# Two stacked residual recurrent layers, an LSTM then a gated unit

A Trainium2 kernel in raw Bass, and a series of changes to it. Each change is traced through the code, then its result is given.

The kernel runs 128 time steps with 128 features on partitions and 32 batch columns, in an unrolled first body of 16 steps, a hardware loop over such bodies and a last body. TensorE sums both layers' gate inputs in PSUM banks (`fo`, `ig`, `a1`), projects the next group of 8 steps ahead into the other bank of each pair, and multiplies split-precision weights by split states. ScalarE applies the sigmoids and tanhs, VectorE forms the cell with a scan, the hidden states and the residual sums, GpSimd prepares the identity, the lower layer-1 weight parts and the initial layer-1 state, and the sync queue moves `x` in and the output out. Counting semaphores such as `f_summed`, `cell_ready`, `low_ready`, `a1_summed` and `u_low_ready` order the engines step by step. Layer 1 trails layer 0 by one step on TensorE and ScalarE and by two on VectorE.

## The reference

~~~python
import numpy as np
import jax
import jax.numpy as jnp
def _softmax(x, axis=-1):
    return jax.nn.softmax(x, axis=axis)
def _gelu(x):
    return jax.nn.gelu(x, approximate=True)
def _silu(x):
    return jax.nn.silu(x)
def _sigmoid(x):
    return jax.nn.sigmoid(x)
def _layernorm(x, axis=-1, eps=1e-05):
    m = jnp.mean(x, axis=axis, keepdims=True)
    v = jnp.var(x, axis=axis, keepdims=True)
    return (x - m) / jnp.sqrt(v + eps)
def _scatter_add(tgt, idx, src, axis=0):
    return tgt.at[idx].add(src)
def _segment_sum(src, seg, n):
    return jax.ops.segment_sum(src, seg, n)
kernel_name = 'mk_cond_resid_d2_seqx_r8_c2f0b0'
def setup_inputs(seed: int=0):
    np.random.seed(seed)
    _w = jnp.asarray
    def _rec_inputs():
        import jax
        import jax.numpy as jnp
        _rk = jax.random.key(seed)
        x = -0.000125 + 0.9999 * jax.random.normal(jax.random.fold_in(_rk, 1), (32, 128, 128), jnp.float32)
        _lenS = 128 - jax.random.randint(jax.random.fold_in(_rk, 7), (32,), 0, max(1, 128 // 4) + 1, jnp.int32)
        _lenS2 = 128 - jax.random.randint(jax.random.fold_in(_rk, 8), (32,), 0, max(1, 128 // 4) + 1, jnp.int32)
        cond_1024 = -0.00493535 + 1.00056 * jax.random.normal(jax.random.fold_in(_rk, 11), (32, 128), jnp.float32)
        return (x, cond_1024)
    x, cond_1024 = _rec_inputs()
    def _L0_cond_setup():
        import jax, jax.numpy as jnp
        import numpy as np
        import math
        N, T, D, H = (64, 64, 128, 128)
        key = jax.random.key(seed)
        k1, k2, k3, k4 = jax.random.split(key, 4)
        x = jax.random.normal(k1, (N, T, D), dtype=jnp.float32)
        h0 = jax.random.normal(k2, (N, H), dtype=jnp.float32)
        Wx = jax.random.normal(k3, (D, 4 * H), dtype=jnp.float32) / math.sqrt(D)
        Wh = jax.random.normal(k4, (H, 4 * H), dtype=jnp.float32) / math.sqrt(H)
        b = jnp.zeros((4 * H,), dtype=jnp.float32)
        return {'x': x, 'h0': h0, 'Wx': Wx, 'Wh': Wh, 'b': b}
    _L0_cond_all = _L0_cond_setup()
    _L0_cond_in = {k: v for k, v in _L0_cond_all.items() if k in ('Wx', 'Wh', 'b')}
    del _L0_cond_all
    def _L1_cond_setup():
        import jax, jax.numpy as jnp
        from jax import lax
        import numpy as np
        B, T, U = (64, 64, 128)
        key = jax.random.key(seed)
        k1, k2, k3 = jax.random.split(key, 3)
        x = jax.random.normal(k1, (B, T, U), dtype=jnp.float32)
        h0 = jax.random.normal(k2, (B, U), dtype=jnp.float32)
        limit = float(np.sqrt(6.0 / (2 * U + 2 * U)))
        weight = jax.random.uniform(k3, (2 * U, 2 * U), minval=-limit, maxval=limit, dtype=jnp.float32)
        bias = jnp.zeros((2 * U,), dtype=jnp.float32)
        return {'x': x, 'h0': h0, 'weight': weight, 'bias': bias}
    _L1_cond_all = _L1_cond_setup()
    _L1_cond_in = {k: v for k, v in _L1_cond_all.items() if k in ('weight', 'bias')}
    del _L1_cond_all
    return {'x': x, 'cond_1024': cond_1024, 'L0_cond_Wx': _L0_cond_in['Wx'], 'L0_cond_Wh': _L0_cond_in['Wh'], 'L0_cond_b': _L0_cond_in['b'], 'L1_cond_weight': _L1_cond_in['weight'], 'L1_cond_bias': _L1_cond_in['bias']}
def reference(x, cond_1024, L0_cond_Wx, L0_cond_Wh, L0_cond_b, L1_cond_weight, L1_cond_bias):
    import jax
    import jax.numpy as jnp
    def _L0_cond_ref(x, h0, Wx, Wh, b):
        import jax, jax.numpy as jnp
        import numpy as np
        import math
        N, T, D, H = (64, 64, 128, 128)
        Hdim = h0.shape[1]
        xW = jnp.einsum('ntd,dg->ntg', x, Wx) + b
        def step(carry, xw_t):
            prev_h, prev_c = carry
            a = xw_t + prev_h @ Wh
            i = jax.nn.sigmoid(a[:, :Hdim])
            f = jax.nn.sigmoid(a[:, Hdim:2 * Hdim])
            o = jax.nn.sigmoid(a[:, 2 * Hdim:3 * Hdim])
            g = jnp.tanh(a[:, 3 * Hdim:])
            next_c = f * prev_c + i * g
            next_h = o * jnp.tanh(next_c)
            return ((next_h, next_c), next_h)
        c0 = jnp.zeros_like(h0)
        _, hs = jax.lax.scan(step, (h0, c0), jnp.swapaxes(xW, 0, 1))
        return jnp.swapaxes(hs, 0, 1)
    def _L1_cond_ref(x, h0, weight, bias):
        import jax, jax.numpy as jnp
        from jax import lax
        import numpy as np
        B, T, U = (64, 64, 128)
        units = h0.shape[-1]
        def step(h, xt):
            cell_inputs = jnp.concatenate([xt, h], axis=-1)
            m = cell_inputs @ weight + bias
            g_act = m[:, :units]
            c_act = m[:, units:]
            c = jnp.tanh(c_act)
            g = jax.nn.sigmoid(g_act + 1.0)
            h_new = g * h + (1.0 - g) * c
            return (h_new, h_new)
        xs = jnp.swapaxes(x, 0, 1)
        _, ys = lax.scan(step, h0, xs)
        return jnp.swapaxes(ys, 0, 1)
    x = x + _L0_cond_ref(x, cond_1024, L0_cond_Wx, L0_cond_Wh, L0_cond_b)
    x = x + _L1_cond_ref(x, cond_1024, L1_cond_weight, L1_cond_bias)
    return x
_drawn_inputs = setup_inputs
def setup_inputs(seed=0):
    import zlib
    import numpy as np
    out = dict(_drawn_inputs(seed))
    spreads = {'L0_cond_b': (0.0, 0.1), 'L1_cond_bias': (0.0, 0.1)}
    factors = {}
    for name, (base, spread) in spreads.items():
        noise = np.random.default_rng([zlib.crc32(name.encode()), seed]).standard_normal(out[name].shape)
        drawn = base * np.exp(spread * noise) if base else spread * noise
        out[name] = jnp.asarray(drawn.astype(out[name].dtype))
    for name, factor in factors.items():
        out[name] = (out[name] * factor).astype(out[name].dtype)
    return out
~~~

## The kernel

This version passes the check below.

~~~python
import concourse.bass as bass
from concourse import mybir
from contextlib import ExitStack
F32 = mybir.dt.float32
F16 = mybir.dt.float16
BF16 = mybir.dt.bfloat16
ALU = mybir.AluOpType
ACT = mybir.ActivationFunctionType
P = 128
N = 32
T = 128
GS = 8
HS = GS // 2
GROUPS = T // GS
HALVES = T // HS
BODY = 2 * GS
SLOTS = BODY // HS
RING = 8
PARTS = 4
QUADRANT = 32
ONE_ROW = 3 * QUADRANT
GATE_I, GATE_F, GATE_O, GATE_G = range(4)
NG = 4
LIFT = 2048.0
def two_layer_recurrence(nc, xt, h_first, wx, wh, b, w1, out_t):
    xt_g = xt.rearrange("d (g c) -> g d c", g=GROUPS)
    xt_h = xt.rearrange("d (g c) -> g d c", g=HALVES)
    out_h = out_t.rearrange("d (g c) -> g d c", g=HALVES)
    ctx = ExitStack()
    with ctx:
        def sb(name, shape, dt=F32):
            return ctx.enter_context(nc.sbuf_tensor(name, shape, dt))
        def bank(name):
            return ctx.enter_context(nc.psum_tensor(name, [P, 512], F32))
        def sem(name):
            return ctx.enter_context(nc.semaphore(name))
        wx_s = sb("wx_s", [P, NG * P])
        wh_raw = sb("wh_raw", [P, NG * P])
        wh_rest = sb("wh_rest", [P, NG * P])
        wh_part = sb("wh_part", [P, 3, NG * P], BF16)
        w1_raw = sb("w1_raw", [P, 2, 2 * P])
        w1x_gate = sb("w1x_gate", [P, P])
        w1x_rest = sb("w1x_rest", [P, 2 * P])
        w1x_part = sb("w1x_part", [P, 3, 2 * P], BF16)
        w1h_rest = sb("w1h_rest", [P, 2 * P])
        w1h_part = sb("w1h_part", [P, 3, 2 * P], BF16)
        bias_rows = sb("bias_rows", [NG + 2, P])
        bias_rest = sb("bias_rest", [NG + 2, P])
        bias_lhs = sb("bias_lhs", [P, P], BF16)
        pick_sum = sb("pick_sum", [P, NG + 2])
        pick = sb("pick", [P, NG + 2], BF16)
        ident = sb("ident", [P, P])
        blank = sb("blank", [P, SLOTS])
        xT = sb("xT", [P, 2, GS * N])
        condT = sb("condT", [P, N])
        hT = sb("hT", [P, RING, N])
        h_high = sb("h_high", [P, PARTS, N], F16)
        h_low = sb("h_low", [P, PARTS, N], F16)
        scan_mul = sb("scan_mul", [P, N, 2])
        scan_add = sb("scan_add", [P, N, 2])
        cell = sb("cell", [P, N, 2])
        out_gate = sb("out_gate", [P, N])
        acts1 = sb("acts1", [P, 4, RING, N])
        pair1 = sb("pair1", [P, 2, N])
        u_rest = sb("u_rest", [P, 2, N])
        u_low = sb("u_low", [P, 2, N], BF16)
        x_add = sb("x_add", [P, SLOTS, HS * N])
        x1T = sb("x1T", [P, RING, N])
        outT = sb("outT", [P, SLOTS, HS * N])
        fo = [bank(f"fo_{i}") for i in range(2)]
        ig = [bank(f"ig_{i}") for i in range(2)]
        late_bank = bank("late_bank")
        forget, tanh_c = late_bank[:, 0:N], late_bank[:, N:2 * N]
        a1 = [bank(f"a1_{i}") for i in range(2)]
        x_in = [sem(f"x_in{i}") for i in range(2)]
        x_add_in = [sem(f"x_add_in{i}") for i in range(SLOTS)]
        cond_in, wx_in, wh_in, w1_in, b_in = sem("cond_in"), sem("wx_in"), sem("wh_in"), sem("w1_in"), sem("b_in")
        out_free = [sem(f"out_free{i}") for i in range(SLOTS)]
        ident_zero, ident_ready = sem("ident_zero"), sem("ident_ready")
        pick_step, pick_ready, bias_ready = sem("pick_step"), sem("pick_ready"), sem("bias_ready")
        blank_ready, cell_zero = sem("blank_ready"), sem("cell_zero")
        wh_split, w1_high, w1_split = sem("wh_split"), sem("w1_high"), sem("w1_split")
        x_projected = sem("x_projected")
        f_summed, g_summed, o_summed = sem("f_summed"), sem("g_summed"), sem("o_summed")
        f_ready, tanh_c_ready, cell_ready = sem("f_ready"), sem("tanh_c_ready"), sem("cell_ready")
        scan_in_ready = sem("scan_in_ready")
        high_ready, h_ready, low_ready = sem("high_ready"), sem("h_ready"), sem("low_ready")
        a1_summed, acts1_ready = sem("a1_summed"), sem("acts1_ready")
        pair1_ready = sem("pair1_ready")
        u_ready, u_rest_ready, u_low_ready = sem("u_ready"), sem("u_rest_ready"), sem("u_low_ready")
        x1_ready, out_ready = sem("x1_ready"), sem("out_ready")
        block = ctx.enter_context(nc.Block())
        def upper(ap):
            return ap.bitcast(BF16).rearrange("p (n two) -> p n two", two=2)[:, :, 1]
        def u_of(j):
            return acts1[:, 2, j % RING, :]
        def gate_bank(q, c):
            both = fo if q in (GATE_F, GATE_O) else ig
            first = q in (GATE_F, GATE_I)
            return both[c][:, 0:GS * N] if first else both[c][:, GS * N:2 * GS * N]
        def gate_step(q, j):
            k = j % GS
            return gate_bank(q, j // GS % 2)[:, k * N:(k + 1) * N]
        def a1_step(j):
            o = (j % GS) * 2 * N
            return a1[j // GS % 2][:, o:o + 2 * N]
        def schedule(eng, body):
            body(0, True, False)
            with eng.Fori(BODY, T - BODY, BODY) as s0:
                body(s0, False, False)
            body(T - BODY, False, True)
        @block.gpsimd
        def _(pool):
            nc.gpsimd.memset(ident[:, :], 0.0).then_inc(ident_zero, 1)
            pool.wait_ge(ident_zero, 1)
            nc.gpsimd.affine_select(out=ident[:, :], in_=ident[:, :], compare_op=ALU.not_equal, fill=1.0,
                                    base=0, pattern=[[-1, P]], channel_multiplier=1).then_inc(ident_ready, 1)
            pool.wait_ge(cond_in, 16)
            nc.gpsimd.tensor_scalar(u_of(RING - 1), condT[:, :], 2.0, None, ALU.mult).then_inc(u_ready, 1)
            pool.wait_ge(u_ready, 1)
            nc.gpsimd.tensor_tensor(u_rest[:, 1, :], u_of(RING - 1), upper(u_of(RING - 1)),
                                    ALU.subtract).then_inc(u_rest_ready, 1)
            pool.wait_ge(u_rest_ready, 1)
            nc.gpsimd.tensor_tensor(u_low[:, 1, :], u_rest[:, 1, :], upper(u_rest[:, 1, :]),
                                    ALU.subtract).then_inc(u_low_ready, 1)
            pool.wait_ge(w1_high, 1)
            nc.gpsimd.tensor_tensor(w1x_rest[:, :], w1x_rest[:, :], w1x_part[:, 0, :],
                                    ALU.subtract).then_inc(w1_split, 1)
            pool.wait_ge(w1_split, 1)
            nc.gpsimd.tensor_copy(w1x_part[:, 1, :], w1x_rest[:, :]).then_inc(w1_split, 1)
            pool.wait_ge(w1_split, 2)
            nc.gpsimd.tensor_tensor(w1x_part[:, 2, :], w1x_rest[:, :], w1x_part[:, 1, :],
                                    ALU.subtract).then_inc(w1_split, 1)
            pool.wait_ge(w1_high, 2)
            nc.gpsimd.tensor_tensor(w1h_rest[:, :], w1h_rest[:, :], w1h_part[:, 0, :],
                                    ALU.subtract).then_inc(w1_split, 1)
            pool.wait_ge(w1_split, 4)
            nc.gpsimd.tensor_copy(w1h_part[:, 1, :], w1h_rest[:, :]).then_inc(w1_split, 1)
            pool.wait_ge(w1_split, 5)
            nc.gpsimd.tensor_tensor(w1h_part[:, 2, :], w1h_rest[:, :], w1h_part[:, 1, :],
                                    ALU.subtract).then_inc(w1_split, 1)
        @block.sync
        def _(sp):
            def load_x(g, slot):
                sp.dma_start(xT[:, slot, :], xt_g[g]).then_inc(x_in[slot], 16)
            def load_add(h, slot):
                sp.dma_start(x_add[:, slot, :], xt_h[h]).then_inc(x_add_in[slot], 16)
            def store(h, slot):
                sp.wait_ge(out_ready, h + 1)
                sp.dma_start(out_h[h], outT[:, slot, :]).then_inc(out_free[slot], 16)
            load_x(0, 0)
            sp.dma_start(wx_s[:, :], wx).then_inc(wx_in, 16)
            sp.dma_start(w1_raw[:, :, :], w1.rearrange("(h k) n -> k h n", h=2)).then_inc(w1_in, 16)
            load_x(1, 1)
            for slot in range(SLOTS):
                load_add(slot, slot)
            sp.wait_ge(x_projected, 1)
            load_x(2, 0)
            def groups(g0, last):
                for c in range(2):
                    g = g0 + c
                    for half in range(2):
                        h, slot = 2 * g + half, 2 * c + half
                        if not last:
                            sp.wait_ge(x1_ready, h + 1)
                            load_add(h + SLOTS, slot)
                        if half == 0 and not (last or (last is None and c == 1)):
                            sp.wait_ge(x_projected, g + 2)
                            load_x(g + 3, 1 - c)
                        store(h, slot)
            groups(0, False)
            with sp.Fori(1, GROUPS // 2 - 2) as b0:
                groups(b0 * 2, False)
            groups(GROUPS - 4, None)
            groups(GROUPS - 2, True)
            for slot in range(SLOTS):
                sp.wait_ge(out_free[slot], 16 * (1 + HALVES // SLOTS))
        @block.tensor
        def _(pe):
            def project0(q, c, start):
                nc.tensor.matmul(gate_bank(q, c), wx_s[:, q * P:(q + 1) * P], xT[:, c, :],
                                 start=start, stop=False, skip_group_check=True)
            def project1(q, c):
                weights = w1x_gate[:, :] if q == 0 else w1_raw[:, 0, P:2 * P]
                return nc.tensor.matmul(a1[c][:, :].rearrange("p (t g n) -> p t g n", t=GS, g=2)[:, :, q, :],
                                        weights, xT[:, c, :].rearrange("p (t n) -> p t n", t=GS),
                                        start=q == 0, stop=False, skip_group_check=True)
            def bias0(qs, c):
                both, step = (fo, GATE_O - GATE_F) if qs == (GATE_F, GATE_O) else (ig, GATE_G - GATE_I)
                to = both[c][:, :].rearrange("p (q n) -> p q n", q=2)
                row = pick[:, qs[0]:qs[1] + 1:step].unsqueeze(2).to_broadcast([P, 2, GS * N])
                nc.tensor.matmul(to, bias_lhs[:, :], row, start=False, stop=False, skip_group_check=True)
            def bias1(c):
                nc.tensor.matmul(a1[c][:, :].rearrange("p (t g n) -> p t g n", t=GS, g=2), bias_lhs[:, :],
                                 pick[:, NG:NG + 2].unsqueeze(1).unsqueeze(3).to_broadcast([P, GS, 2, N]),
                                 start=False, stop=False, skip_group_check=True)
            def first_state(q, done=None):
                mm = nc.tensor.matmul(gate_step(q, 0), wh_raw[:, q * P:(q + 1) * P], condT[:, :],
                                      start=False, stop=True, skip_group_check=True)
                if done is not None:
                    mm.then_inc(done, 1)
            def high(q, j):
                for w in range(3):
                    nc.tensor.matmul(gate_step(q, j), wh_part[:, w, q * P:(q + 1) * P], h_high[:, (j - 1) % PARTS, :],
                                     start=False, stop=False, skip_group_check=True)
            def low(q, j, done=None):
                for w in range(2):
                    mm = nc.tensor.matmul(gate_step(q, j), wh_part[:, w, q * P:(q + 1) * P],
                                          h_low[:, (j - 1) % PARTS, :], start=False, stop=w == 1,
                                          skip_group_check=True)
                if done is not None:
                    mm.then_inc(done, 1)
            def layer1_input(j):
                for q in range(2):
                    to = a1_step(j)[:, q * N:(q + 1) * N]
                    for w in range(3):
                        nc.tensor.matmul(to, w1x_part[:, w, q * P:(q + 1) * P], h_high[:, j % PARTS, :],
                                         start=False, stop=False, skip_group_check=True)
                    for w in range(2):
                        nc.tensor.matmul(to, w1x_part[:, w, q * P:(q + 1) * P], h_low[:, j % PARTS, :],
                                         start=False, stop=False, skip_group_check=True)
            def layer1_state(j, parts, moving):
                for q in range(2):
                    for w in range(parts):
                        mm = nc.tensor.matmul(a1_step(j)[:, q * N:(q + 1) * N], w1h_part[:, w, q * P:(q + 1) * P],
                                              moving, start=False, stop=parts == 1, skip_group_check=True)
                return mm
            def layer1_high(r, j):
                pe.wait_ge(u_ready, r + 1)
                layer1_state(j, 3, upper(u_of(j - 1)))
            def layer1_rest(r, j):
                pe.wait_ge(u_rest_ready, r + 1)
                layer1_state(j, 2, upper(u_rest[:, (j - 1) % 2, :]))
            def layer1_low(r, j):
                pe.wait_ge(u_low_ready, r + 1)
                layer1_state(j, 1, u_low[:, (j - 1) % 2, :]).then_inc(a1_summed, 1)
            pe.wait_ge(x_in[0], 16)
            pe.wait_ge(wx_in, 16)
            for q in (GATE_F, GATE_I, GATE_G, GATE_O):
                project0(q, 0, q in (GATE_F, GATE_I))
            pe.wait_ge(pick_ready, 1)
            pe.wait_ge(bias_ready, 1)
            for qs in ((GATE_F, GATE_O), (GATE_I, GATE_G)):
                bias0(qs, 0)
            pe.wait_ge(wh_in, 16)
            pe.wait_ge(cond_in, 16)
            def body(s0, first, last):
                for j in range(BODY):
                    s, m, k = s0 + j, j // GS, j % GS
                    other = (m + 1) % 2
                    more = not (last and m == 1)
                    r, l = s - 1, (j - 1) % BODY
                    if first and j == 0:
                        first_state(GATE_F, f_summed)
                        first_state(GATE_I)
                        first_state(GATE_G, g_summed)
                        pe.wait_ge(f_ready, 1)
                        first_state(GATE_O, o_summed)
                        pe.wait_ge(w1_high, 1)
                        project1(0, 0)
                        project1(1, 0).then_inc(x_projected, 1)
                        bias1(0)
                    else:
                        if first and j == 1:
                            pe.wait_ge(wh_split, 4)
                        pe.wait_ge(high_ready, s)
                        for q in (GATE_F, GATE_I, GATE_G, GATE_O):
                            high(q, j)
                        pe.wait_ge(low_ready, s)
                        low(GATE_F, j, f_summed)
                        low(GATE_I, j)
                        low(GATE_G, j, g_summed)
                        if first and j == 1:
                            pe.wait_ge(w1_split, 6)
                        else:
                            pe.wait_ge(acts1_ready, s - 1)
                        layer1_input(l)
                        layer1_high(r, l)
                        pe.wait_ge(f_ready, s + 1)
                        low(GATE_O, j, o_summed)
                        layer1_rest(r, l)
                    if more:
                        if k == 0:
                            pe.wait_ge(x_in[other], s0 + 16 * m + 16)
                            project0(GATE_F, other, True)
                        if k == 1:
                            project0(GATE_O, other, False)
                        if k == 2:
                            project0(GATE_I, other, True)
                        if k == 3:
                            project0(GATE_G, other, False)
                        if k == 4:
                            project1(0, other)
                        if k == 5:
                            project1(1, other).then_inc(x_projected, 1)
                        if k == 6:
                            bias0((GATE_F, GATE_O), other)
                        if k == 7:
                            bias0((GATE_I, GATE_G), other)
                            bias1(other)
                    if not (first and j == 0):
                        layer1_low(r, l)
            schedule(pe, body)
            pe.wait_ge(acts1_ready, T - 1)
            pe.wait_ge(low_ready, T)
            layer1_input(BODY - 1)
            layer1_high(T - 1, BODY - 1)
            layer1_rest(T - 1, BODY - 1)
            layer1_low(T - 1, BODY - 1)
        @block.scalar
        def _(act):
            act.dma_start(bias_rows[:, :], b).then_inc(b_in, 16)
            act.dma_start(wh_raw[:, :], wh).then_inc(wh_in, 16)
            act.dma_start(condT[:, :], h_first).then_inc(cond_in, 16)
            act.wait_ge(blank_ready, SLOTS)
            nc.scalar.activation(blank[:, 0:1], blank[:, 0:1], ACT.Sigmoid)
            act.wait_ge(w1_in, 16)
            nc.scalar.activation(w1x_gate[:, :], w1_raw[:, 0, 0:P], ACT.Copy, scale=0.5)
            nc.scalar.activation(w1x_rest[:, 0:P], w1_raw[:, 0, 0:P], ACT.Copy, scale=0.5 / LIFT)
            nc.scalar.activation(w1x_rest[:, P:2 * P], w1_raw[:, 0, P:2 * P], ACT.Copy, scale=1.0 / LIFT)
            nc.scalar.activation(w1x_part[:, 0, 0:P], w1_raw[:, 0, 0:P], ACT.Copy, scale=0.5 / LIFT)
            nc.scalar.activation(w1x_part[:, 0, P:2 * P], w1_raw[:, 0, P:2 * P], ACT.Copy,
                                 scale=1.0 / LIFT).then_inc(w1_high, 1)
            nc.scalar.activation(w1h_rest[:, 0:P], w1_raw[:, 1, 0:P], ACT.Copy, scale=0.25)
            nc.scalar.activation(w1h_rest[:, P:2 * P], w1_raw[:, 1, P:2 * P], ACT.Copy, scale=0.5)
            nc.scalar.activation(w1h_part[:, 0, 0:P], w1_raw[:, 1, 0:P], ACT.Copy, scale=0.25)
            nc.scalar.activation(w1h_part[:, 0, P:2 * P], w1_raw[:, 1, P:2 * P], ACT.Copy,
                                 scale=0.5).then_inc(w1_high, 1)
            def gates(s, j):
                act.wait_ge(f_summed, s + 1)
                nc.scalar.activation(forget[:, :], gate_step(GATE_F, j), ACT.Sigmoid).then_inc(f_ready, 1)
                act.wait_ge(g_summed, s + 1)
                nc.scalar.activation(scan_mul[:, :, 1], gate_step(GATE_I, j), ACT.Sigmoid)
                nc.scalar.activation(scan_add[:, :, 0], gate_step(GATE_G, j), ACT.Tanh).then_inc(scan_in_ready, 1)
                act.wait_ge(o_summed, s + 1)
                nc.scalar.activation(out_gate[:, :], gate_step(GATE_O, j), ACT.Sigmoid)
            def state(s):
                act.wait_ge(cell_ready, s + 1)
                nc.scalar.activation(tanh_c[:, :], cell[:, :, 1], ACT.Tanh).then_inc(tanh_c_ready, 1)
            def layer1(r, j):
                i = (j - 1) % RING
                act.wait_ge(a1_summed, r + 1)
                nc.scalar.activation(acts1[:, 0:4:3, i, :], a1_step(j).rearrange("p (g n) -> p g n", g=2), ACT.Tanh)
                nc.scalar.activation(acts1[:, 1, i, :], a1_step(j)[:, 0:N], ACT.Tanh,
                                     scale=-1.0).then_inc(acts1_ready, 1)
            def body(s0, first, last):
                for j in range(BODY):
                    s = s0 + j
                    gates(s, j)
                    state(s)
                    if not (first and j == 0):
                        layer1(s - 1, (j - 1) % BODY)
            schedule(act, body)
            layer1(T - 1, BODY - 1)
        @block.vector
        def _(dve):
            steps = [0]
            def then(ins):
                steps[0] += 1
                ins.then_inc(pick_step, 1)
                dve.wait_ge(pick_step, steps[0])
            for slot in range(SLOTS):
                nc.vector.memset(blank[:, slot:slot + 1], 0.0).then_inc(blank_ready, 1)
            nc.vector.memset(scan_mul[:, :, :].rearrange("p n two -> p (n two)"), 0.0).then_inc(out_free[0], 16)
            nc.vector.memset(scan_add[:, :, :].rearrange("p n two -> p (n two)"), 0.0).then_inc(out_free[1], 16)
            nc.vector.memset(cell[:, :, :].rearrange("p n two -> p (n two)"), 0.0).then_inc(cell_zero, 1)
            nc.vector.memset(forget[:, :], 0.0).then_inc(out_free[2], 16)
            then(nc.vector.memset(bias_lhs[:, :], 0.0))
            nc.vector.memset(bias_lhs[ONE_ROW:P, :], 1.0).then_inc(out_free[3], 16)
            dve.wait_ge(ident_ready, 1)
            then(nc.vector.tensor_tensor(pick_sum[:, :], ident[:, 0:NG + 2], ident[:, QUADRANT:QUADRANT + NG + 2],
                                         ALU.add))
            then(nc.vector.tensor_tensor(pick_sum[:, :], pick_sum[:, :],
                                         ident[:, 2 * QUADRANT:2 * QUADRANT + NG + 2], ALU.add))
            then(nc.vector.tensor_tensor(pick_sum[:, NG:NG + 1], pick_sum[:, NG:NG + 1],
                                         ident[:, ONE_ROW:ONE_ROW + 1], ALU.add))
            nc.vector.tensor_copy(pick[:, 0:NG], pick_sum[:, 0:NG])
            nc.vector.tensor_scalar(pick[:, NG:NG + 1], pick_sum[:, NG:NG + 1], 0.5, None, ALU.mult)
            nc.vector.tensor_copy(pick[:, NG + 1:NG + 2], pick_sum[:, NG + 1:NG + 2]).then_inc(pick_ready, 1)
            dve.wait_ge(b_in, 16)
            then(nc.vector.tensor_tensor(bias_rest[:, :], bias_rows[:, :], upper(bias_rows[:, :]), ALU.subtract))
            nc.vector.tensor_tensor(bias_lhs[0:NG + 2, :], bias_rest[:, :], upper(bias_rest[:, :]), ALU.subtract)
            nc.vector.tensor_copy(bias_lhs[QUADRANT:QUADRANT + NG + 2, :], upper(bias_rest[:, :]))
            nc.vector.tensor_copy(bias_lhs[2 * QUADRANT:2 * QUADRANT + NG + 2, :],
                                  upper(bias_rows[:, :])).then_inc(bias_ready, 1)
            dve.wait_ge(wh_in, 16)
            nc.vector.tensor_scalar(wh_part[:, 0, :], wh_raw[:, :], 1.0 / LIFT, None, ALU.mult).then_inc(wh_split, 1)
            dve.wait_ge(wh_split, 1)
            nc.vector.scalar_tensor_tensor(out=wh_rest[:, :], in0=wh_raw[:, :], scalar=1.0 / LIFT,
                                           in1=wh_part[:, 0, :], op0=ALU.mult,
                                           op1=ALU.subtract).then_inc(wh_split, 1)
            dve.wait_ge(wh_split, 2)
            nc.vector.tensor_copy(wh_part[:, 1, :], wh_rest[:, :]).then_inc(wh_split, 1)
            dve.wait_ge(wh_split, 3)
            nc.vector.tensor_tensor(wh_part[:, 2, :], wh_rest[:, :], wh_part[:, 1, :],
                                    ALU.subtract).then_inc(wh_split, 1)
            def keep(s, first):
                if first:
                    dve.wait_ge(cell_zero, 1)
                dve.wait_ge(f_ready, s + 1)
                nc.vector.tensor_tensor(scan_add[:, :, 1], forget[:, :], cell[:, :, 1],
                                        ALU.mult).then_inc(scan_in_ready, 1)
            def cell_state(s):
                dve.wait_ge(scan_in_ready, 2 * s + 2)
                nc.vector.tensor_tensor_scan(cell[:, :, :].rearrange("p n two -> p (n two)"),
                                             scan_mul[:, :, :].rearrange("p n two -> p (n two)"),
                                             scan_add[:, :, :].rearrange("p n two -> p (n two)"),
                                             0.0, ALU.mult, ALU.add).then_inc(cell_ready, 1)
            def hidden(s, j):
                dve.wait_ge(tanh_c_ready, s + 1)
                nc.vector.scalar_tensor_tensor(out=h_high[:, j % PARTS, :], in0=out_gate[:, :], scalar=LIFT,
                                               in1=tanh_c[:, :], op0=ALU.mult, op1=ALU.mult).then_inc(high_ready, 1)
                nc.vector.tensor_tensor(hT[:, j % RING, :], out_gate[:, :], tanh_c[:, :], ALU.mult).then_inc(h_ready, 1)
                dve.wait_ge(h_ready, s + 1)
                nc.vector.scalar_tensor_tensor(out=h_low[:, j % PARTS, :], in0=hT[:, j % RING, :], scalar=LIFT,
                                               in1=h_high[:, j % PARTS, :], op0=ALU.mult,
                                               op1=ALU.subtract).then_inc(low_ready, 1)
            def layer1(r, j):
                i = (j - 1) % RING
                dve.wait_ge(acts1_ready, r + 1)
                nc.vector.scalar_tensor_tensor(out=pair1[:, :, :], in0=acts1[:, 0:2, i, :], scalar=1.0,
                                               in1=acts1[:, 2:4, i, :], op0=ALU.add,
                                               op1=ALU.mult).then_inc(pair1_ready, 1)
                dve.wait_ge(pair1_ready, r + 1)
                nc.vector.scalar_tensor_tensor(out=u_of(j), in0=pair1[:, 0, :], scalar=0.5,
                                               in1=pair1[:, 1, :], op0=ALU.mult,
                                               op1=ALU.add).then_inc(u_ready, 1)
                dve.wait_ge(u_ready, r + 2)
                nc.vector.tensor_tensor(u_rest[:, j % 2, :], u_of(j), upper(u_of(j)),
                                        ALU.subtract).then_inc(u_rest_ready, 1)
            def layer1_low(r, j):
                dve.wait_ge(u_rest_ready, r + 2)
                nc.vector.tensor_tensor(u_low[:, j % 2, :], u_rest[:, j % 2, :], upper(u_rest[:, j % 2, :]),
                                        ALU.subtract).then_inc(u_low_ready, 1)
            def add_layer0(slot, x_count):
                o = slot % 2 * HS
                dve.wait_ge(x_add_in[slot], x_count)
                nc.vector.tensor_tensor(x1T[:, o:o + HS, :].rearrange("p t n -> p (t n)"),
                                        hT[:, o:o + HS, :].rearrange("p t n -> p (t n)"),
                                        x_add[:, slot, :], ALU.add).then_inc(x1_ready, 1)
            def add_layer1(slot, free):
                o = slot % 2 * HS
                dve.wait_ge(out_free[slot], free)
                nc.vector.scalar_tensor_tensor(
                    out=outT[:, slot, :], in0=acts1[:, 2, o:o + HS, :].rearrange("p t n -> p (t n)"), scalar=0.5,
                    in1=x1T[:, o:o + HS, :].rearrange("p t n -> p (t n)"),
                    op0=ALU.mult, op1=ALU.add).then_inc(out_ready, 1)
            def until_cell(s0, j, first):
                s, half, k = s0 + j, j // HS, j % HS
                slot = (half - 1) % SLOTS
                if not (first and j < 2):
                    layer1(s - 2, (j - 2) % BODY)
                keep(s, first and j == 0)
                if not (first and j < 2):
                    layer1_low(s - 2, (j - 2) % BODY)
                cell_state(s)
                if k == 0 and not (first and half == 0):
                    add_layer0(slot, s0 + 16 if half else s0)
                if k == 2 and not (first and half == 0):
                    add_layer1(slot, s0 + 16 if half else s0)
            def body(s0, first):
                for j in range(BODY):
                    if not (first and j == 0):
                        hidden(s0 + j - 1, (j - 1) % BODY)
                    until_cell(s0, j, first)
            body(0, True)
            with dve.Fori(BODY, T - BODY, BODY) as s0:
                body(s0, False)
            body(T - BODY, False)
            hidden(T - 1, BODY - 1)
            layer1(T - 2, BODY - 2)
            layer1_low(T - 2, BODY - 2)
            add_layer0(SLOTS - 1, 16 * (HALVES // SLOTS))
            layer1(T - 1, BODY - 1)
            add_layer1(SLOTS - 1, 16 * (HALVES // SLOTS))
_INS = ["x", "cond_1024", "L0_cond_Wx", "L0_cond_Wh", "biases", "L1_cond_weight"]
def kernel(**inputs):
    import numpy as _np
    import concourse.bacc as _bacc
    from concourse import mybir as _mybir
    from concourse.bass_utils import run_bass_kernel_spmd as _run
    nc = _bacc.Bacc("TRN2", target_bir_lowering=False, num_devices=1)
    x = _np.asarray(inputs["x"])
    n, t, d = x.shape
    laid = {
        "x": x.transpose(2, 1, 0).reshape(d, t * n),
        "cond_1024": _np.asarray(inputs["cond_1024"]).T,
        "L0_cond_Wx": _np.asarray(inputs["L0_cond_Wx"]),
        "L0_cond_Wh": _np.asarray(inputs["L0_cond_Wh"]),
        "biases": _np.concatenate([_np.asarray(inputs["L0_cond_b"]).reshape(-1, d),
                                   _np.asarray(inputs["L1_cond_bias"]).reshape(-1, d)]),
        "L1_cond_weight": _np.asarray(inputs["L1_cond_weight"]),
    }
    arrays, args = {}, []
    for name in _INS:
        a = _np.ascontiguousarray(laid[name])
        arrays[f"in_{name}_dram"] = a
        args.append(nc.dram_tensor(f"in_{name}_dram", a.shape, _mybir.dt.from_np(a.dtype), kind="ExternalInput").ap())
    out = nc.dram_tensor("out_0_dram", (d, t * n), F32, kind="ExternalOutput").ap()
    two_layer_recurrence(nc, *args, out)
    r = _run(nc, [arrays], core_ids=[0])
    return _np.ascontiguousarray(r.results[0]["out_0_dram"].reshape(d, t, n).transpose(2, 1, 0))
~~~

## The check

Each version is built for the chip and then run in the instruction-level simulator with its race detector on. The run must end, and the outputs must be finite and agree with the reference within bounds. A version can fail by a data race (a PSUM bank conflict among them), a semaphore race, a deadlock, NaN or inf, wrong values, a read of memory that it has not written, or a refusal by the build. The simulator fills memory that was never written with NaN and refuses most reads of bytes that still belong to an earlier tile.

## Change 1, to the kernel above

~~~diff
--- before.py
+++ after.py
@@ -58,7 +58,7 @@
         h_low = sb("h_low", [P, PARTS, N], F16)
         scan_mul = sb("scan_mul", [P, N, 2])
         scan_add = sb("scan_add", [P, N, 2])
-        cell = sb("cell", [P, N, 2])
+        forget = sb("forget", [P, N])
         out_gate = sb("out_gate", [P, N])
         acts1 = sb("acts1", [P, 4, RING, N])
         pair1 = sb("pair1", [P, 2, N])
@@ -69,8 +69,9 @@
         outT = sb("outT", [P, SLOTS, HS * N])
         fo = [bank(f"fo_{i}") for i in range(2)]
         ig = [bank(f"ig_{i}") for i in range(2)]
-        late_bank = bank("late_bank")
-        forget, tanh_c = late_bank[:, 0:N], late_bank[:, N:2 * N]
+        cell_bank, tanh_bank = bank("cell_bank"), bank("tanh_bank")
+        cell = cell_bank[:, 0:2 * N].rearrange("p (n two) -> p n two", two=2)
+        tanh_c = tanh_bank[:, 0:N]
         a1 = [bank(f"a1_{i}") for i in range(2)]
         x_in = [sem(f"x_in{i}") for i in range(2)]
         x_add_in = [sem(f"x_add_in{i}") for i in range(SLOTS)]
@@ -279,6 +280,7 @@
                         pe.wait_ge(f_ready, s + 1)
                         low(GATE_O, j, o_summed)
                         layer1_rest(r, l)
+                        layer1_low(r, l)
                     if more:
                         if k == 0:
                             pe.wait_ge(x_in[other], s0 + 16 * m + 16)
@@ -298,8 +300,6 @@
                         if k == 7:
                             bias0((GATE_I, GATE_G), other)
                             bias1(other)
-                    if not (first and j == 0):
-                        layer1_low(r, l)
             schedule(pe, body)
             pe.wait_ge(acts1_ready, T - 1)
             pe.wait_ge(low_ready, T)
~~~

The change moves `cell` and `tanh_c` into separate PSUM banks, moves `forget` to SBUF, and issues `layer1_low` directly after `layer1_rest` on the tensor queue. Two things are to be checked: whether `layer1_low`'s wait on `u_low_ready` can be met without any later tensor-queue instruction, and whether each vector instruction in `keep` and `hidden` takes at most one tensor input from PSUM.

At step `s` the tensor queue's `layer1_low(r, l)` has `r = s - 1` and waits for `u_low_ready` at `s`. GpSimd posts one increment and VectorE one per step, so VectorE's call for `s - 2` brings the count to `s`. That call follows `keep(s)`, whose wait on `f_ready` at `s + 1` ScalarE meets after `low(GATE_F, j, f_summed)`, issued earlier in step `s`. VectorE's `layer1(s - 2)` rests on `a1_summed` at `s - 1`, posted in step `s - 1`. Only earlier tensor instructions are needed. The projections now behind it write `a1[other]` for `k` of 4, 5 and 7, when `l` lies in `a1[m]`.

`keep` reads `forget` from SBUF and `cell[:, :, 1]` from `cell_bank`. `hidden` reads `out_gate` from SBUF with `tanh_c` from `tanh_bank` twice, then `hT` and `h_high`. The PSUM inputs number 1, 1, 1 and 0. ScalarE's read of `cell` ends before `tanh_c_ready` reaches `s + 1`, which `hidden(s)` awaits ahead of `keep(s + 1)`. Eight banks fill PSUM exactly.

Verdict: it passes the check.

Result: the version passed the check.

## Change 2, on top of change 1

~~~diff
--- before.py
+++ after.py
@@ -58,7 +58,6 @@
         h_low = sb("h_low", [P, PARTS, N], F16)
         scan_mul = sb("scan_mul", [P, N, 2])
         scan_add = sb("scan_add", [P, N, 2])
-        forget = sb("forget", [P, N])
         out_gate = sb("out_gate", [P, N])
         acts1 = sb("acts1", [P, 4, RING, N])
         pair1 = sb("pair1", [P, 2, N])
@@ -69,9 +68,9 @@
         outT = sb("outT", [P, SLOTS, HS * N])
         fo = [bank(f"fo_{i}") for i in range(2)]
         ig = [bank(f"ig_{i}") for i in range(2)]
-        cell_bank, tanh_bank = bank("cell_bank"), bank("tanh_bank")
+        cell_bank, act_bank = bank("cell_bank"), bank("act_bank")
         cell = cell_bank[:, 0:2 * N].rearrange("p (n two) -> p n two", two=2)
-        tanh_c = tanh_bank[:, 0:N]
+        forget, tanh_c = act_bank[:, 0:N], act_bank[:, N:2 * N]
         a1 = [bank(f"a1_{i}") for i in range(2)]
         x_in = [sem(f"x_in{i}") for i in range(2)]
         x_add_in = [sem(f"x_add_in{i}") for i in range(SLOTS)]
~~~

The change moves `forget` from SBUF into a PSUM bank, `act_bank`, which it shares with `tanh_c`, while `cell` stays in `cell_bank`. Two things are to be checked: whether ScalarE and VectorE accesses to `forget` and `tanh_c` in `act_bank` never overlap in time, and whether the `tensor_tensor` in `keep` takes at most one tensor input from PSUM.

`forget` takes columns 0 to 31 of `act_bank` and `tanh_c` columns 32 to 63, so both sit in one 2 KiB bank. ScalarE writes `forget` for step `s` after `f_summed` reaches `s + 1`; from step 1 on, TensorE gets there behind `pe.wait_ge(low_ready, s)`, which VectorE meets at the end of `hidden(s - 1)`, after both reads of `tanh_c`. `keep(s)` reads `forget` behind `f_ready`, and ScalarE writes `tanh_c` behind `cell_ready` at `s + 1`, posted after `keep(s)`. The accesses alternate without overlap.

In `keep`, `nc.vector.tensor_tensor(scan_add[:, :, 1], forget[:, :], cell[:, :, 1],` now has `forget` from `act_bank` as its first tensor input and `cell` from `cell_bank` as its second. That is two PSUM inputs. The Trainium skill's page "PSUM — Partial Sum Buffer" allows a VectorE instruction one, and states that the second would be read as zeros without an error. Separate banks do not lift that limit. `body(0, True)` reaches this instruction through `until_cell` at step 0, and the build refuses it there.

Verdict: the build refuses it.

Result: the version was refused by the build.

~~~text
AssertionError: tensor_tensor: in0 and in1 cannot both be in PSUM; an instruction reads at most one non-scalar input from PSUM (copy one to SBUF first)
  line 465, in _: body(0, True)
  line 464, in body: until_cell(s0, j, first)
  line 452, in until_cell: keep(s, first and j == 0)
  line 400, in keep: nc.vector.tensor_tensor(scan_add[:, :, 1], forget[:, :], cell[:, :, 1],
~~~

## Change 3, on top of change 1

~~~diff
--- before.py
+++ after.py
@@ -56,10 +56,11 @@
         hT = sb("hT", [P, RING, N])
         h_high = sb("h_high", [P, PARTS, N], F16)
         h_low = sb("h_low", [P, PARTS, N], F16)
+        forget = sb("forget", [P, N])
         scan_mul = sb("scan_mul", [P, N, 2])
         scan_add = sb("scan_add", [P, N, 2])
-        forget = sb("forget", [P, N])
         out_gate = sb("out_gate", [P, N])
+        tanh_c = sb("tanh_c", [P, N])
         acts1 = sb("acts1", [P, 4, RING, N])
         pair1 = sb("pair1", [P, 2, N])
         u_rest = sb("u_rest", [P, 2, N])
@@ -69,9 +70,8 @@
         outT = sb("outT", [P, SLOTS, HS * N])
         fo = [bank(f"fo_{i}") for i in range(2)]
         ig = [bank(f"ig_{i}") for i in range(2)]
-        cell_bank, tanh_bank = bank("cell_bank"), bank("tanh_bank")
-        cell = cell_bank[:, 0:2 * N].rearrange("p (n two) -> p n two", two=2)
-        tanh_c = tanh_bank[:, 0:N]
+        state_bank = bank("state_bank")
+        cell = state_bank[:, 0:2 * N].rearrange("p (n two) -> p n two", two=2)
         a1 = [bank(f"a1_{i}") for i in range(2)]
         x_in = [sem(f"x_in{i}") for i in range(2)]
         x_add_in = [sem(f"x_add_in{i}") for i in range(SLOTS)]
@@ -280,7 +280,6 @@
                         pe.wait_ge(f_ready, s + 1)
                         low(GATE_O, j, o_summed)
                         layer1_rest(r, l)
-                        layer1_low(r, l)
                     if more:
                         if k == 0:
                             pe.wait_ge(x_in[other], s0 + 16 * m + 16)
@@ -300,6 +299,8 @@
                         if k == 7:
                             bias0((GATE_I, GATE_G), other)
                             bias1(other)
+                    if not (first and j == 0):
+                        layer1_low(r, l)
             schedule(pe, body)
             pe.wait_ge(acts1_ready, T - 1)
             pe.wait_ge(low_ready, T)
~~~

The change moves `tanh_c` to SBUF, keeps `cell` alone in a PSUM bank named `state_bank`, and issues `layer1_low` after the next group's projections and biases again. Two things are to be checked: whether ScalarE's read of `cell` in `state` and VectorE's accesses to `state_bank` never overlap, and whether `a1_step` holds its full sum when `layer1_low` increments `a1_summed`.

`state(s)` waits for `cell_ready` at `s + 1`, posted by the scan that writes `cell`, and its tanh posts `tanh_c_ready` on completion. Between that scan and `hidden(s)` VectorE issues only `add_layer0` and `add_layer1`, which use `hT`, `x_add`, `x1T`, `acts1` and `outT`, all in SBUF. `hidden(s)` waits for `tanh_c_ready` at `s + 1`, and `keep(s + 1)`, the next access to `state_bank`, stands behind it. TensorE never uses that bank, so the two engines take turns on it. `keep` has one PSUM input, `cell`.

For one layer-1 step TensorE issues 10 matmuls in `layer1_input`, 6 in `layer1_high`, 4 in `layer1_rest` and 2 in `layer1_low`; the last carries `a1_summed`. The Trainium skill's page "TensorE: Matmul & The Clock Gate" states that matmuls complete in program order, so all 22 are in. The clearing `project1(0, other)` runs at `k == 4`, when `l` is in `a1[m]` and every step of `a1[other]` has been summed, so no partial sum is lost. The next `layer1_input` waits for `acts1_ready` at `r + 1`, after ScalarE's read.

Verdict: it passes the check.

Result: the version passed the check.
